# A change to a kernel

A Trainium2 kernel in raw Bass. Each change is traced through the code before it is run; then its result is given, and at the end why.

## The inputs

From the reference program:

~~~python
kernel_name = 'mk_flamingo_gated_d2_seqx_r8_9461d8'
~~~

The reference program's inputs, by name, type and shape:

~~~text
x: float32 [32, 64, 128]
ctx_1024: float32 [32, 64, 128]
g_xattn: float32 [2]
g_ffn: float32 [2]
L0_xattn_gamma_x: float32 [128]
L0_xattn_beta_x: float32 [128]
L0_xattn_gamma_l: float32 [128]
L0_xattn_beta_l: float32 [128]
L0_xattn_Wq: float32 [128, 512]
L0_xattn_Wkv: float32 [128, 1024]
L0_xattn_Wo: float32 [512, 128]
L0_ffn_W_r: float32 [128, 128]
L0_ffn_W_k: float32 [128, 128]
L0_ffn_W_v: float32 [128, 128]
L0_ffn_mu_r: float32 [128]
L0_ffn_mu_k: float32 [128]
L1_ffn_router_w: float32 [8, 128]
L1_ffn_w1: float32 [8, 512, 128]
L1_ffn_b1: float32 [8, 512]
L1_ffn_w2: float32 [8, 128, 512]
L1_ffn_b2: float32 [8, 128]
~~~

## The kernel

This version passes the check below. Parts that the changes do not touch are left out, as marked.

~~~python
from contextlib import ExitStack
import numpy as np
import concourse.bass as bass
from concourse import mybir
FP32, FP16, BF16, I32 = mybir.dt.float32, mybir.dt.float16, mybir.dt.bfloat16, mybir.dt.int32
ALU, ACT, AXL = mybir.AluOpType, mybir.ActivationFunctionType, mybir.AxisListType
B, T, D = 32, 64, 128
TB = 2
NT = B // TB
EPS = 1e-5
H0, HD0 = 8, 64
NP = H0 // 2
INNER = H0 * HD0
H1, HD1 = 16, 8
E, F = 8, 512
FC = F // 128
REG = B * T + 128
NULL = E * REG
TOK = B * T
# ... lines 20 to 27 stand in the diff
UP_BANKS = (2, 3, 6, 7)
RSQRT_MAGIC = 0x5F3759DF
class Steps:
    def __init__(self, eng, sem):
        self.eng, self.sem, self.base, self.n = eng, sem, 0, 0
    def at(self, base):
        self.base, self.n = base, 0
    def done(self, instruction):
        self.n += 1
        return instruction.then_inc(self.sem, 1)
    def wait(self, but=0):
        self.eng.wait_ge(self.sem, self.base + self.n - but)
# ... lines 40 to 48 left out
    for half in range(2):
        o, i = slice(half_d * half, half_d * (half + 1)), slice(half_d * (1 - half), half_d * (2 - half))
        st.done(g.tensor_tensor(out=ht[:, :, o], in0=hs[:, :, i], in1=sin[:, o].unsqueeze(1).to_broadcast([128, n, half_d]), op=ALU.mult))
    st.wait()
    st.done(g.tensor_tensor(out=hd, in0=hs, in1=cos[:, :].unsqueeze(1).to_broadcast([128, n, HD1]), op=ALU.mult))
    st.wait()
    st.done(g.tensor_tensor(out=dst, in0=dst, in1=tmp, op=ALU.add))
    st.wait()
def slots(eng, body, table=None, ahead=0):
    def four(i, last=False):
# ... lines 59 to 65 left out
    with eng.Fori(1, SLOTS // 4 - 1) as i:
        four(i)
    four(SLOTS // 4 - 1, True)
# ... lines 69 to 78 stand in the diff
def after(k, n):
    return not isinstance(k, int) or k >= n
def program(nc, a, out):
    ctx = ExitStack()
    with ctx:
        def sb(name, shape, dt=FP32):
            return ctx.enter_context(nc.sbuf_tensor(name, shape, dt))
        def sem(name):
            return ctx.enter_context(nc.semaphore(name))
        joint = sb("joint", [128, B * D])
        x_res = sb("x_res", [128, NT * D])
        gates = sb("gates", [128, 4])
        tanh_g = sb("tanh_g", [128, 4])
        ident = sb("ident", [128, 128])
        ident_h = sb("ident_h", [128, 128], FP16)
        ident_b = sb("ident_b", [128, 128], BF16)
        ones_f = sb("ones_f", [128, 1])
        ones_h = sb("ones_h", [128, 1], FP16)
        stat4 = sb("stat4", [128, 2, NT, 6])
        mv4 = sb("mv4", [128, 2, NT, 2])
# ... lines 99 to 105 stand in the diff
        cos1 = sb("cos1", [128, 8])
        sin1 = sb("sin1", [128, 8])
        q_ext = sb("q_ext", [128, H1, 8], FP16)
# ... lines 109 to 114 stand in the diff
        b1_raw = sb("b1_raw", [E * FC, 128])
        b1T = sb("b1T", [128, E * FC])
        b2_row = sb("b2_row", [1, E * D])
        ones_row = sb("ones_row", [1, 128])
        tri = sb("tri", [128, 128], FP16)
# ... lines 120 to 128 left out
        def sb0(name, shape, dt=FP32):
            return early.enter_context(nc.sbuf_tensor(name, shape, dt))
# ... lines 131 to 159 left out
        prob = sb0("prob", [128, 2, H0, TB, T])
        prob_s = sb0("prob_s", [128, 2, 2, H0, TB, T], FP16)
        y_odd = sb0("y_odd", [128, D])
        rden = sb0("rden", [128, 2, H0])
# ... lines 164 to 171 stand in the diff
        v1_s = sb0("v1_s", [128, 2, NT * D], FP16)
        q1_s = sb0("q1_s", [128, 2, NT * D], FP16)
        q_st = sb0("q_st", [128, 2, H1, 4, 8], FP16)
# ... lines 175 to 185 stand in the diff
        w1_s = sb0("w1_s", [128, 2, E * FC * 128], FP16)
        w2T = sb0("w2T", [128, E * FC * D])
        top = sb0("top", [128, RT, 8])
        rs = sb0("rs", [128, 8, RT])
        picked = sb0("picked", [128, RT, E], FP16)
        slot_at = sb0("slot_at", [128, 2, NT], I32)
        count = sb0("count", [128, 2, E])
# ... lines 193 to 204 left out
        def over(k, *shape):
            n = int(np.prod(shape))
            at = spent[k]
            spent[k] += n
            assert spent[k] <= E * FC * D
# ... lines 210 to 217 stand in the diff
        rows = over(1, 4, ROW)
        hid = w1_raw[:, 0:16, :].rearrange("p (j c) f -> p j c f", c=FC)
        y_out = over(1, 4, D)
        rows_d = nc.dram_tensor("rows_by_expert", (NULL + 128, ROW), FP32, kind="Internal").ap()
        y_d = nc.dram_tensor("results", (2 * TOK + (E + 1) * 128 + SLOTS * 128, D), FP32, kind="Internal").ap()
        bank = [ctx.enter_context(nc.psum_tensor(f"bank{i}", [128, 512], FP32)) for i in range(8)]
        s = {}
        for name in (
            "consts_in weights_in x_in0 x_in1 x_in2 x_in3 x_res_in out_done ident_up select_up vec_step pool_step q_zero tanh_ready "
# ... lines 227 to 237 stand in the diff
            s[name] = sem(name)
        block = ctx.enter_context(nc.Block())
        @block.sync
        def _(sp):
# ... lines 242 to 248 left out
            for t, dst in ((a["L0_xattn_gamma_x"], gamma_j[0:64, :]), (a["L0_xattn_gamma_l"], gamma_j[64:128, :]),
                           (a["L0_xattn_beta_x"], beta_j[0:64, :]), (a["L0_xattn_beta_l"], beta_j[64:128, :])):
                sp.dma_start(dst, t.partition_broadcast(64)).then_inc(s["consts_in"], 16)
# ... lines 252 to 256 left out
            sp.dma_start(x_res[:, :].rearrange("p (n d) -> p n d", d=D), tok).then_inc(s["x_res_in"], 16)
            for n, name in enumerate(("L0_ffn_W_r", "L0_ffn_W_k", "L0_ffn_W_v")):
                sp.dma_start(ffn_raw[:, n, :], a[name]).then_inc(s["ffn_in"], 16)
            for n, name in enumerate(("L0_ffn_mu_r", "L0_ffn_mu_k")):
                sp.dma_start(mix_w[:, n:n + 1], a[name].rearrange("(d a) -> d a", a=1)).then_inc(s["ffn_in"], 16)
            for t, dst in (("cos1", cos1[:, :]), ("sin1", sin1[:, :]), ("q_ext", q_ext[:, :, :]), ("k_ext", k_ext[:, :, :])):
                sp.dma_start(dst, a[t]).then_inc(s["c_consts"], 16)
            sp.dma_start(ctx_tok[:, :].rearrange("p (n d) -> p n d", d=D),
                         a["ctx_1024"].rearrange("(n b) t d -> (b t) n d", b=TB)).then_inc(s["kv_in"], 16)
# ... lines 266 to 276 left out
            for e in range(E):
                at = sp.value_load(per_ei[0:1, 1, e:e + 1], min_val=0, max_val=NULL - 128)
# ... lines 279 to 281 left out
            def load_rows(k, j, _):
                at = sp.value_load(tab_i[0:1, bass.ds(k, 1)], min_val=0, max_val=NULL)
# ... lines 284 to 303 left out
        def _(pool):
# ... lines 305 to 385 left out
            g.tensor_tensor(out=v1_s[:, 1], in0=ctx_tok[:, :], in1=v1_s[:, 0], op=ALU.subtract).then_inc(s["c_kv"], 1)
# ... lines 387 to 391 left out
            def stack_k(t, u):
                if not (isinstance(t, int) and t < 2):
                    pool.wait_ge(s["c_turn"], t - 1)
                for n, j in enumerate((0, 0, 1)):
                    i = cast(k_st[:, u, :, n, :], heads_of(k1_s, t, j), [128, H1, 8])
                i.then_inc(s["c_st"], 1)
            def stack_q(t, u):
                if not (isinstance(t, int) and t < 2):
                    pool.wait_ge(s["c_turn2"], t - 1)
                for n, j in enumerate((0, 1, 0)):
                    cast(q_st[:, u, :, n, :], heads_of(q1_s, t, j), [128, H1, 8])
                g.memset(q_st[:, u, :, 3, 4:5], 0.0).then_inc(s["c_q"], 1)
            def blocks_v(t, u):
# ... lines 405 to 411 left out
                i.then_inc(s["c_v"], 1)
# ... lines 413 to 415 left out
            pool.wait_ge(s["c_qs"], 1)
# ... lines 417 to 420 left out
            def turn1(t, u):
                if not isinstance(t, int) or t + 3 < NT:
                    stack_k(t + 3, 1 - u)
                if not isinstance(t, int) or t + 1 < NT:
# ... lines 425 to 433 stand in the diff
            turn1(0, 0)
            turn1(1, 1)
            pool.wait_ge(s["c_qs"], 2)
# ... lines 437 to 450 stand in the diff
                pool.wait_ge(s["e_out"], k + 1)
                if not isinstance(k, int) or k + 2 < SLOTS:
# ... lines 453 to 460 left out
        def _(act):
# ... lines 462 to 468 left out
            g.activation(wvT[:, :, :], bank[6][:, :].rearrange("p (a d) -> p a d", d=D), ACT.Copy).then_inc(s["wv_copied"], 1)
            for half in range(2):
                act.wait_ge(s["wvo_mm"], half + 1)
                g.activation(wvo[:, half:H0:2, :], bank[4 + half][:, :].rearrange("p (a d) -> p a d", d=D),
                             ACT.Copy).then_inc(s["wvo_up"], 1)
            act.wait_ge(s["q_zero"], 1)
            def x_turned(t, u):
                act.wait_ge(s["a_turn"], t + 1)
                g.activation(xT[:, u], bank[2][:, 0:256].bitcast(FP16).rearrange("p (h b k) -> p h b k", h=2, b=TB),
                             ACT.Copy).then_inc(s["a_xT"], 1)
# ... lines 479 to 493 left out
            def exps(t, u, b):
                act.wait_ge(s["a_sT"], TB * t + b + 1)
                g.activation(prob[:, u, :, b, :], bank[6 + b][:, :].rearrange("p (h q) -> p h q", h=H0), ACT.Exp,
                             scale=HD0 ** -0.5).then_inc(s["a_exp"], 1)
# ... lines 498 to 501 left out
            def nmax_out(t, u):
                act.wait_ge(s["a_nturn"], t + 1)
                g.activation(nmaxT[:, u, :], bank[3][0:8, 64:128].bitcast(BF16), ACT.Copy).then_inc(s["a_nmaxT"], 1)
# ... lines 505 to 533 left out
            with act.Fori(1, NT // 2 - 1) as i:
                turn(2 * i, 0)
                turn(2 * i + 1, 1)
# ... lines 537 to 554 stand in the diff
            for gi in range(NG):
# ... lines 556 to 561 stand in the diff
                if gi >= 2:
                    act.wait_ge(s["b_v"], gi - 1)
                g.activation(act_k[:, u], bank[4][:, :], ACT.Relu).then_inc(s["b_relu"], 1)
                act.wait_ge(s["b_relu"], gi + 1)
                g.activation(act_k[:, u], act_k[:, u], ACT.Square).then_inc(s["b_sq"], 1)
                act.wait_ge(s["b_r"], gi + 1)
                if gi >= 2:
                    act.wait_ge(s["b_x2"], gi - 1)
# ... lines 570 to 575 stand in the diff
                if not (isinstance(t, int) and t < 2):
                    act.wait_ge(s["c_sT"], t - 1)
                    act.wait_ge(s["c_kbd"], t - 1)
                g.activation(kT1[:, u], pt[:, 0], ACT.Copy).then_inc(s["c_k_out"], 1)
                g.activation(qT1[:, u], pt[:, 1], ACT.Copy).then_inc(s["c_q1_out"], 1)
# ... lines 581 to 588 stand in the diff
                    act.wait_ge(s["c_pl"], t - 1)
                    act.wait_ge(s["c_pv"], t - 1)
                for half in range(2):
                    c = slice(512 * half, 512 * half + 512)
                    i = g.activation(p1[:, u, c], bank[4 + half][:, :], ACT.Exp, scale=HD1 ** -0.5)
# ... lines 594 to 602 stand in the diff
                    k_q1_out(t + 2, u)
# ... lines 604 to 609 stand in the diff
                    zT_chunks[0] += 1
                    act.wait_ge(s["r_zT"], zT_chunks[0])
                    g.activation(zTr[:, at * D:(at + n) * D], bank[7][:, 0:n * D], ACT.Copy).then_inc(s["r_zTs"], 1)
            def route_exp(r):
# ... lines 614 to 623 stand in the diff
                    act.wait_ge(s["e_y"], k - 3)
                for c in range(FC):
                    i = g.activation(hid[:, j, c], bank[UP_BANKS[j]][:, c * 128:(c + 1) * 128], ACT.Gelu,
                                     bias=b1T[:, bass.ds(expert[j] * FC + c, 1)])
                i.then_inc(s["e_hid"], 1)
            act.wait_ge(s["r_exps"], 1)
            slots(act, gelus, experts_i)
        @block.vector
        def _(vec):
            g = nc.vector
            st = Steps(vec, s["vec_step"])
            def rsqrt(y, v, tmp, out_sem=None):
                half, sq, bits = tmp
# ... lines 637 to 657 left out
            var, y, h, sq, bits, w = (nwt[:, i, :] for i in range(6))
# ... lines 659 to 662 left out
            hi = slice(64, 128)
# ... lines 664 to 691 left out
            for hl in range(2):
                src = wk_s[:, hl, :].rearrange("p (h a d) -> p h a d", a=2, d=HD0 // 2)
                dst = wkr_s[:, hl, :].rearrange("p (h a d) -> p h a d", a=2, d=HD0 // 2)
# ... lines 695 to 728 left out
            def residual(t, u):
# ... lines 730 to 732 left out
                for h in range(H0):
# ... lines 734 to 736 left out
                    dst = y_odd[:, :] if h % 2 else xr
# ... lines 738 to 753 left out
            def mean_var(first, count, k):
                st.wait()
                for t in range(first, first + count):
                    st.done(g.bn_aggr(mv4[:, k, t, :], stat4[:, k, t, :]))
# ... lines 758 to 791 left out
            st.at(n0 + per * NT - 1)
            def rstd(k, first, count):
                st.wait()
                var, y, h, sq, bits = (nwt4[:, k, n, first:first + count] for n in range(5))
# ... lines 796 to 831 stand in the diff
                st.done(g.scalar_tensor_tensor(out=recept[:, u], in0=recept[:, u], scalar=1.0, in1=bank[6][:, :], op0=ALU.add, op1=ALU.mult))
                st.wait()
                xr = x_res[:, gi * GT * D:(gi + 1) * GT * D]
                g.scalar_tensor_tensor(out=xr, in0=recept[:, u], scalar=half_g[:, 0:1], in1=xr, op0=ALU.mult, op1=ALU.add).then_inc(s["b_x2"], 1)
            def weights_low(k):
# ... lines 837 to 850 stand in the diff
                st.wait()
# ... lines 852 to 880 stand in the diff
                for i in range(4):
                    r = slice(32 * i, 32 * i + 32)
                    last = g.tensor_copy(dst[r, u, :, :, i, :].rearrange("p g b k -> p (g b) k"),
                                         src[r, u].rearrange("p g (b k) -> p (g b) k", b=TB))
                last.then_inc(ready, 1)
            def k_blocks(t, u):
                vec.wait_ge(s["c_k_out"], t + 1)
                blocks(t, u, kT1, k_bd, s["c_kbd"])
            def max1(t, u):
                vec.wait_ge(s["c_s"], t + 1)
                vec.wait_ge(s["c_turn"], t + 1)
                for half in range(2):
# ... lines 893 to 903 stand in the diff
            def output1(t, u):
                vec.wait_ge(s["c_pv"], t + 1)
                pv = bank[6][:, 0:272].rearrange("p (a b e) -> p a b e", a=H1 // 2, b=TB)
# ... lines 907 to 914 left out
                st.wait()
                xr = x_res[:, bass.ds(t * D, D)]
# ... lines 917 to 923 stand in the diff
            def before(t):
                return n1 + extra[0] + (per1 * t - per1 if not isinstance(t, int) or t else 0)
            def turn1(t, u):
                st.at(before(t))
                more = not isinstance(t, int) or t + 1 < NT
                if more:
                    k_blocks(t + 1, 1 - u)
                if not isinstance(t, int) or t:
                    output1(t - 1, 1 - u)
                if more:
                    max1(t + 1, 1 - u)
                if not isinstance(t, int) or t:
# ... lines 936 to 962 stand in the diff
            def prefix(src, spare, n):
                dst, other = spare
                cols = lambda x, lo, hi: x[:, :, lo:hi] if len(x.shape) == 3 else x[:, lo:hi]
                step = 1
                while step < n:
# ... lines 968 to 970 left out
                    src, dst, other = dst, other, dst
                    step *= 2
                return src
            def route_gates(r):
                first, n = ROUTED[r]
                vec.wait_ge(s["r_log"], r + 1)
                lg, above, equal, run, run2, ex, gates_ = (rt[:, k, 0:ROUTED[r][1]] for k in range(7))
                st.done(g.tensor_copy(lg, bank[7][:, 0:n * E].rearrange("p (j e) -> p j e", e=E)))
                st.wait()
                for j in range(n):
                    st.done(g.max(top[:, j], lg[:, j]))
                st.wait()
                m1 = top[:, 0:n, 0:1].to_broadcast([128, n, E])
                m2 = top[:, 0:n, 1:2].to_broadcast([128, n, E])
                g.tensor_tensor(out=ex, in0=lg, in1=m1, op=ALU.subtract).then_inc(s["r_less"], 1)
                st.done(g.tensor_tensor(out=above, in0=lg, in1=m2, op=ALU.is_gt))
                st.done(g.tensor_tensor(out=equal, in0=lg, in1=m2, op=ALU.is_equal))
                st.wait()
                counted = prefix(equal, (run, run2), E)
                st.done(g.tensor_reduce(out=rs[:, 0, 0:n], in_=above, axis=AXL.X, op=ALU.add))
                st.wait()
                st.done(g.tensor_scalar(out=rs[:, 0, 0:n], in0=rs[:, 0, 0:n], scalar1=-1.0, scalar2=2.0, op0=ALU.mult, op1=ALU.add))
                st.wait()
                st.done(g.tensor_tensor(out=counted, in0=counted, in1=rs[:, 0, 0:n].unsqueeze(2).to_broadcast([128, n, E]), op=ALU.is_le))
                st.wait()
                st.done(g.tensor_tensor(out=equal, in0=equal, in1=counted, op=ALU.mult))
                st.wait()
                st.done(g.tensor_tensor(out=above, in0=above, in1=equal, op=ALU.add))
                st.wait()
                g.tensor_copy(picked[:, 0:n, :], above).then_inc(s["r_pick"], 1)
            def route_weights(r):
                above, ex, gates_ = (rt[:, k, 0:ROUTED[r][1]] for k in (1, 5, 6))
                n = ROUTED[r][1]
                vec.wait_ge(s["r_pick"], r + 1)
                vec.wait_ge(s["r_exp"], r + 1)
                st.done(g.tensor_tensor(out=ex, in0=ex, in1=above, op=ALU.mult))
                st.wait()
                st.done(g.tensor_reduce(out=rs[:, 1, 0:n], in_=ex, axis=AXL.X, op=ALU.add))
                st.wait()
                st.done(g.reciprocal(rs[:, 2, 0:n], rs[:, 1, 0:n]))
                st.wait()
                st.done(g.tensor_scalar(out=rs[:, 2, 0:n], in0=rs[:, 2, 0:n], scalar1=tanh_g[:, 3:4], scalar2=None, op0=ALU.mult))
                st.wait()
                st.done(g.tensor_tensor(out=gates_, in0=ex, in1=rs[:, 2, 0:n].unsqueeze(2).to_broadcast([128, n, E]), op=ALU.mult))
            def route_slots(r):
                at, n = ROUTED[r]
# ... lines 1017 to 1019 left out
                first, total = region[:, :], count[:, (r + 1) % 2]
                here = bank[7][:, RT * E:RT * E + E]
                if r:
                    first = per_e[:, 0]
# ... lines 1024 to 1047 left out
                g.tensor_copy(slot_at[:, 1, at:at + n], rs[:, 5, 0:n]).then_inc(s["r_slots"], 1)
            def tables():
# ... lines 1050 to 1060 left out
                at = lambda x: x.unsqueeze(1).to_broadcast([128, SLOTS, E])
# ... lines 1062 to 1065 left out
                first, row, gap = (tab[:, k] for k in range(3))
# ... lines 1067 to 1084 left out
                g.tensor_copy(tab_i[:, :], row).then_inc(s["r_tab"], 1)
# ... lines 1086 to 1088 left out
                for n in reversed(range(DIGITS - 1)):
                    st.wait()
                    st.done(g.scalar_tensor_tensor(out=digits, in0=digits, scalar=float(E), in1=digit(n), op0=ALU.mult, op1=ALU.add))
                st.wait()
                g.tensor_copy(experts_i[:, :], digits).then_inc(s["r_exps"], 1)
# ... lines 1094 to 1111 stand in the diff
                if after(k, 2):
                    vec.wait_ge(s["e_up"], k - 1)
                g.tensor_copy(rT[:, j % 2], bank[j % 2][:, 0:128].bitcast(FP16).rearrange("p (h k) -> p h k", h=2)).then_inc(s["e_xT"], 1)
                if after(k, 4):
                    vec.wait_ge(s["e_out"], k - 3)
                g.tensor_tensor(out=y_row[:, j:j + 1], in0=rows[:, j, D:D + 1], in1=null_off[:, bass.ds(k, 1)], op=ALU.add).then_inc(s["e_ex"], 1)
# ... lines 1118 to 1130 left out
            vec.wait_ge(s["r_tab"], 1)
# ... lines 1132 to 1135 left out
            for gi in range(NG):
# ... lines 1137 to 1139 left out
                g.tensor_tensor(out=x_res[:, c], in0=x_res[:, c], in1=joint[:, c], op=ALU.add).then_inc(s["f_half"], 1)
                vec.wait_ge(s["f_half"], gi + 1)
                g.tensor_tensor(out=x_res[:, c], in0=x_res[:, c], in1=joint[:, NT * D + gi * GT * D:NT * D + (gi + 1) * GT * D],
                                op=ALU.add).then_inc(s["f_x"], 1)
        @block.tensor
        def _(pe):
# ... lines 1146 to 1167 left out
            def product(dst, w, x, cols):
                for n, (i, j) in enumerate(((0, 0), (0, 1), (1, 0))):
                    last = g.matmul(dst, w[:, i, cols], x[j], start=n == 0, stop=n == 2)
# ... lines 1171 to 1214 left out
            def attend(t, u):
                for b in range(TB):
                    pe.wait_ge(s["a_pl"], TB * t + b + 1)
                    for n, (i, j) in enumerate(((0, 0), (0, 1), (1, 0))):
                        last = g.matmul(bank[6 + b][:, :], x_s[:, u, i, b, :], prob_s[:, u, j, :, b, :], start=n == 0, stop=n == 2)
# ... lines 1220 to 1269 left out
            pe.wait_ge(s["ffn_in"], 80)
# ... lines 1271 to 1275 left out
            g.transpose(bank[3][:, 416:416 + E], rw_raw[:, :], ident[0:E, 0:E]).then_inc(s["ffn_turned"], 1)
            pe.wait_ge(s["ffn_wT_up"], 1)
            def z_turn(gi, u):
                pe.wait_ge(s["b_z"], gi + 1)
                if gi:
                    pe.wait_ge(s["b_zTs"], gi)
                for j in range(GT):
# ... lines 1283 to 1296 stand in the diff
                if gi:
                    pe.wait_ge(s["b_x2"], gi)
# ... lines 1299 to 1305 stand in the diff
                    pe.wait_ge(s["d_ws"], k - 1)
                    if k - 2 < E:
# ... lines 1308 to 1324 left out
            def turn_kq(t, u):
                pe.wait_ge(s["c_st"], t + 1)
                pe.wait_ge(s["c_q"], t + 1)
                if not (isinstance(t, int) and t == 0):
                    pe.wait_ge(s["c_q1_out"], t)
# ... lines 1330 to 1334 left out
                i.then_inc(s["c_turn"], 1)
            def scores1(t, u):
                pe.wait_ge(s["c_kbd"], t + 1)
                pe.wait_ge(s["c_q1_out"], t + 1)
                if not (isinstance(t, int) and t == 0):
                    pe.wait_ge(s["c_max"], t)
# ... lines 1341 to 1343 left out
                                     qT1[:, u, k, 64 * b:64 * b + 64], k_bd[:, u, k, b].rearrange("p i k -> p (i k)"), start=True, stop=True)
                i.then_inc(s["c_s"], 1)
# ... lines 1346 to 1352 stand in the diff
                i.then_inc(s["c_turn2"], 1)
            def scores1_t(t, u):
                pe.wait_ge(s["c_qbd"], t + 1)
# ... lines 1356 to 1361 left out
                i.then_inc(s["c_sT"], 1)
            def attend1(t, u):
                pe.wait_ge(s["c_pl"], t + 1)
                pe.wait_ge(s["c_v"], t + 1)
                if not (isinstance(t, int) and t == 0):
                    pe.wait_ge(s["c_x3"], t)
                for p in range(H1 // 2):
                    for n, (i, j) in enumerate(((0, 0), (0, 1), (1, 0))):
                        last = g.matmul(bank[6][:, p * 34:p * 34 + 34], p1_s[:, u, i, p * 128:(p + 1) * 128],
                                        v_bd[:, u, j, p].rearrange("p b e -> p (b e)"), start=n == 0, stop=n == 2)
                last.then_inc(s["c_pv"], 1)
            pe.wait_ge(s["b_x2"], NG)
# ... lines 1374 to 1379 left out
            def turn1(t, u):
                more = not isinstance(t, int) or t + 1 < NT
                if more:
                    scores1(t + 1, 1 - u)
                if not isinstance(t, int) or t + 2 < NT:
                    turn_kq(t + 2, u)
                if more:
                    turn_q2(t + 1, 1 - u)
                attend1(t, u)
                if more:
                    scores1_t(t + 1, 1 - u)
            zT_chunks = [0]
            def route_logits(r):
                n = ROUTED[r][1]
                pe.wait_ge(s["r_z"], r + 1)
                if r:
                    pe.wait_ge(s["r_slots"], r)
                for at in range(0, n, 4):
# ... lines 1398 to 1404 stand in the diff
                for j in range(n):
                    i = g.matmul(bank[7][:, j * E:(j + 1) * E], zTr[:, j * D:(j + 1) * D], rwT[:, :], start=True, stop=True)
                i.then_inc(s["r_log"], 1)
            def route_ranks(r):
                n = ROUTED[r][1]
                pe.wait_ge(s["r_pick"], r + 1)
                flat = picked[:, 0:n, :].rearrange("p j e -> p (j e)")
                g.matmul(bank[7][:, 0:n * E], tri[:, :], flat, start=True, stop=False)
                for k in range(1, n):
                    g.matmul(bank[7][:, k * E:n * E], ones_sq[:, :], flat[:, 0:(n - k) * E], start=False, stop=k == n - 1)
# ... lines 1415 to 1424 stand in the diff
                    pe.wait_ge(s["e_xT"], k - 1)
                r16 = rows[:, j, 0:D].bitcast(FP16)
                for hl in range(2):
                    i = g.transpose(bank[j % 2][:, 0:128].bitcast(FP16)[:, hl * 128:(hl + 1) * 128], r16[:, hl * 128:(hl + 1) * 128], ident_h[:, :])
# ... lines 1429 to 1438 left out
            def down(k, j, expert):
# ... lines 1440 to 1442 left out
                dst = bank[4 + j % 2][:, 0:D]
# ... lines 1444 to 1447 left out
            pe.wait_ge(s["r_exps"], 1)
# ... lines 1449 to 1470 left out
        return (np.arange(T, dtype=f32)[:, None] * inv[None, :]).astype(f32)
# ... lines 1472 to 1513 left out
~~~

## The check

Each version is built for the chip and then run in the instruction-level simulator with its race detector on. The run must end, and the outputs must be finite and agree with the reference within bounds. A version can fail by a data race, a semaphore race, a deadlock, NaN or inf, wrong values, a read of memory that it has not written, or a refusal by the build. The simulator fills memory that was never written with NaN and refuses most reads of bytes that still belong to an earlier tile. The race detector takes semaphore waits and drains, with what follows from them, as order. Queue order serves between TensorE's matmuls and transposes, except in the row-tile case below; on another engine it does not order a compute instruction's write after an earlier compute instruction's read, whatever the distance. It also counts as data races, when nothing orders them, two engines on one PSUM bank and 32-partition quadrant, reads included; two matmuls from different row tiles of one tiling mode into one bank and quadrant; and two Pool instructions in which different Q7 cores both read or both write the same 16 partitions, the cores being counted from each operand's start partition. A wait on an engine's compute instruction covers its earlier compute instructions. Most reads of SBUF or PSUM bytes last written under another tensor's name are refused, padding included.

## Change 1, to the kernel above

~~~diff
--- before.py
+++ after.py
@@ -20,8 +20,8 @@
 DIGITS = 6
 SLOTS = 40
 ROW = D + 2
-ROUTED = ((0, 6), (6, 6), (12, 4))
-RT = 6
+ROUTED = ((0, 10), (10, 6))
+RT = 10
 GT = 4
 NG = NT // GT
 K_PAIRS = ((2, 4), (3, 5), (0, 0), (1, 1))
@@ -69,10 +69,12 @@
 def turns_and_routes(eng, turn, routes):
     turn(0, 0)
     turn(1, 1)
-    with eng.Fori(1, 3) as i:
+    if 2 in routes:
+        routes[2]()
+    with eng.Fori(1, 5) as i:
         turn(2 * i, 0)
         turn(2 * i + 1, 1)
-    for t in range(6, NT):
+    for t in range(10, NT):
         if t in routes:
             routes[t]()
         turn(t, t % 2)
@@ -99,7 +101,7 @@
         nwt4 = sb("nwt4", [128, 2, 5, NT])
         mix_w = sb("mix_w", [128, 4])
         ffn_raw = sb("ffn_raw", [128, 3, D])
-        ffn_wT = sb("ffn_wT", [128, 3, D])
+        ffn_wT = sb("ffn_wT", [128, 5, D])
         half_g = sb("half_g", [128, 1])
         z = sb("z", [128, 2, GT * D])
         own_row = sb("own_row", [128, TB], FP16)
@@ -109,6 +111,7 @@
         k_ext = sb("k_ext", [128, H1, 8], FP16)
         ctx_tok = sb("ctx_tok", [128, NT * D])
         half_w = NT // 2 * D
+        zTr, z_all = joint[:, 0:RT * D], joint[:, 2 * half_w:2 * half_w + RT * D]
         k_f, k_tmp, q_f, q_tmp = (joint[:, k * half_w:(k + 1) * half_w] for k in range(4))
         w1_raw = sb("w1_raw", [128, E * FC, D])
         w2_raw = sb("w2_raw", [128, E, F])
@@ -164,8 +167,7 @@
         ax = sb0("ax", [128, 2, H0, TB, T])
         early.close()
         early = ExitStack()
-        zT = sb0("zT", [128, 2, GT * TB, T + 1])
-        mixed = sb0("mixed", [128, 2, 2, GT * TB, T])
+        zT = sb0("zT", [128, 2, 2, GT * TB, T])
         act_k = sb0("act_k", [128, 2, GT * D])
         recept = sb0("recept", [128, 2, GT * D])
         k1_s = sb0("k1_s", [128, 2, NT * D], FP16)
@@ -175,11 +177,10 @@
         k_st = sb0("k_st", [128, 2, H1, 4, 8], FP16)
         v_bd = sb0("v_bd", [128, 2, 2, H1 // 2, TB, 17], FP16)
         qT1 = sb0("qT1", [128, 2, 4, 128], FP16)
-        qT2 = sb0("qT2", [128, 2, 4, 128], FP16)
         kT1 = sb0("kT1", [128, 2, 4, 128], FP16)
         q_bd = sb0("q_bd", [128, 2, 4, TB, 4, T], FP16)
         k_bd = sb0("k_bd", [128, 2, 4, TB, 4, T], FP16)
-        p1 = mixed[:, :, :, :, :].rearrange("p u a b q -> p u (a b q)")
+        p1 = sb0("p1", [128, 2, H1 * T])
         p1_s = sb0("p1_s", [128, 2, 2, H1 * T], FP16)
         rden1 = sb0("rden1", [128, 2, H1 // 2, TB])
         o1 = sb0("o1", [128, 2, D])
@@ -210,8 +211,7 @@
             axes = "abc"[:len(shape)]
             flat = (w1_raw, w2_raw)[k][:, :, :].rearrange("p a b -> p (a b)")[:, at:at + n]
             return flat.rearrange("p (" + " ".join(axes) + ") -> p " + " ".join(axes), **dict(zip(axes[1:], shape[1:])))
-        row_buf = [over(r // 2, 2, n, ROW) for r, (_, n) in enumerate(ROUTED)]
-        zTr = over(1, RT * D)
+        row_buf = [over(r, 2, n, ROW) for r, (_, n) in enumerate(ROUTED)]
         rt = over(1, 14, RT, E)
         big = over(0, 2, SLOTS, E)
         tab = over(0, 3, SLOTS)
@@ -227,11 +227,11 @@
             "w_split wv_turned wv_copied wvo_mm wvo_up stats_up "
             "a_norm a_split a_turn a_xT a_proj a_projq a_q a_qk a_rope a_k a_kb a_s a_nmax a_nturn a_nmaxT "
             "a_sT a_exp a_ph a_pl a_den a_rden a_ax a_axs a_y a_x1 "
-            "ffn_in ffn_turned ffn_wT_up zT_zero half_up b_z b_zT b_zTs b_mix b_k b_r b_tanh b_relu b_sq b_v b_x2 "
-            "c_consts kv_in c_vh c_kv c_own c_ext c_zero c_ln c_qs c_q c_st c_v c_turn c_k_out c_q1_out c_kbd c_s c_max c_turn2 c_q2_out c_qbd c_sT "
+            "ffn_in ffn_turned ffn_wT_up mix_up b_ln b_z b_zT b_zTs b_k b_r b_tanh b_relu b_sq b_v b_x2 "
+            "c_consts kv_in c_vh c_kv c_own c_ext c_zero c_rstd c_ln c_qs c_q c_st c_v c_turn c_k_out c_q1_out c_kbd c_s c_max c_turn2 c_qbd c_sT "
             "c_exp c_ph c_pl c_pv c_o c_x3 "
             "moe_in moe_in2 d_w d_wl d_ws moe_consts pads_up "
-            "r_z r_zT r_zTs r_log r_less r_exp r_pick r_rank r_slots r_sent r_tab r_exps r_pad "
+            "r_rstd r_z r_high r_zT r_zTs r_log r_less r_exp r_pick r_rank r_slots r_sent r_tab r_exps r_pad "
             "e_row0 e_row1 e_row2 e_row3 e_turn e_xT e_ex e_gate e_up e_hid e_y e_out e_sent0 e_sent1 e_sent2 e_sent3 "
             "f_y0 f_y1 f_y2 f_y3 f_half f_x"
         ).split():
@@ -425,9 +425,9 @@
                     blocks_v(t + 1, 1 - u)
                 if not isinstance(t, int) or t + 3 < NT:
                     stack_q(t + 3, 1 - u)
-            def send_rows(r, js):
+            def send_rows(r):
                 pool.wait_ge(s["r_slots"], r + 1)
-                for j in js:
+                for j in range(ROUTED[r][1]):
                     for c in range(2):
                         g.indirect_dma_start(rows_d, bass.IndirectOffsetOnAxis(ap=slot_at[:, c, ROUTED[r][0] + j:ROUTED[r][0] + j + 1], axis=0),
                                              row_buf[r][:, c, j, :], None).then_inc(s["r_sent"], 16)
@@ -437,14 +437,10 @@
             with pool.Fori(1, 6) as i:
                 turn1(2 * i, 0)
                 turn1(2 * i + 1, 1)
-            turn1(12, 0)
-            send_rows(0, range(0, 2))
-            turn1(13, 1)
-            send_rows(0, range(2, 4))
-            turn1(14, 0)
-            send_rows(0, range(4, 6))
-            send_rows(1, range(0, 6))
-            send_rows(2, range(0, 4))
+            for t in range(12, NT - 1):
+                turn1(t, t % 2)
+            send_rows(0)
+            send_rows(1)
             def weight_out(k, j):
                 g.tensor_tensor(out=y_gate[:, j:j + 1], in0=rows[:, j, D + 1:D + 2], in1=ones_f[:, :], op=ALU.mult).then_inc(s["e_gate"], 1)
             def send(k, j, _):
@@ -537,18 +533,41 @@
             turn(NT - 2, 0, 1)
             turn(NT - 1, 1, 0)
             act.wait_ge(s["ffn_turned"], 1)
-            g.activation(ffn_wT[:, :, :], bank[3][:, 0:384].rearrange("p (a d) -> p a d", d=D), ACT.Copy)
+            act.wait_ge(s["mix_up"], 1)
+            for n in range(4):
+                g.activation(ffn_wT[:, n, :], bank[3][:, (n % 2) * D:(n % 2 + 1) * D], ACT.Copy, scale=mix_w[:, n:n + 1])
+            g.activation(ffn_wT[:, 4, :], bank[3][:, 2 * D:3 * D], ACT.Copy)
             g.activation(b1T[:, :], bank[3][:, 384:384 + E * FC], ACT.Copy)
             g.activation(rwT[:, :], bank[3][:, 416:416 + E], ACT.Copy).then_inc(s["ffn_wT_up"], 1)
             def z_out(gi, u):
                 act.wait_ge(s["b_zT"], gi + 1)
                 if gi >= 2:
-                    act.wait_ge(s["b_mix"], gi - 1)
-                g.activation(zT[:, u, :, 1:T + 1], bank[2][:, :].rearrange("p (b q) -> p b q", q=T), ACT.Copy).then_inc(s["b_zTs"], 1)
+                    act.wait_ge(s["b_r"], gi - 1)
+                zz = bank[2][:, :].rearrange("p (b q) -> p b q", q=T)
+                g.activation(zT[:, u, 0], zz, ACT.Copy)
+                g.activation(zT[:, u, 1, :, 1:T], zz[:, :, 0:T - 1], ACT.Copy).then_inc(s["b_zTs"], 1)
             def weights_out(k):
                 act.wait_ge(s["d_w"], k + 1)
                 dst = w1_s[:, 0, :] if k < E else w2T[:, :]
                 g.activation(dst[:, F * (k % E):F * (k % E + 1)], bank[k % 2][:, :], ACT.Copy).then_inc(s["d_ws"], 1)
+            def normalize(k, first, count, dst):
+                for j in range(count):
+                    t = first + j
+                    i = g.activation(dst[:, j * D:(j + 1) * D], x_res[:, t * D:(t + 1) * D], ACT.Identity,
+                                     scale=nwt4[:, k, 1, t:t + 1], bias=nwt4[:, k, 0, t:t + 1])
+                return i
+            def ffn_head(gi):
+                if gi >= 2:
+                    act.wait_ge(s["b_zT"], gi - 1)
+                normalize(0, GT * gi, GT, z[:, gi % 2]).then_inc(s["b_z"], 1)
+            def queries_norm(half):
+                act.wait_ge(s["c_rstd"], half + 1)
+                if half:
+                    act.wait_ge(s["c_qs"], half)
+                normalize(1, half * (NT // 2), NT // 2, q_f).then_inc(s["c_ln"], 1)
+            act.wait_ge(s["b_ln"], 1)
+            ffn_head(0)
+            ffn_head(1)
             z_out(0, 0)
             act.wait_ge(s["kv_in"], 16)
             g.activation(v1_s[:, 0], ctx_tok[:, :], ACT.Copy).then_inc(s["c_vh"], 1)
@@ -556,6 +575,8 @@
                 u = gi % 2
                 if gi + 1 < NG:
                     z_out(gi + 1, 1 - u)
+                if gi + 2 < NG:
+                    ffn_head(gi + 2)
                 weights_out(4 * gi)
                 weights_out(4 * gi + 1)
                 act.wait_ge(s["b_k"], gi + 1)
@@ -570,6 +591,8 @@
                 g.activation(recept[:, u], bank[5][:, :], ACT.Tanh, scale=0.5).then_inc(s["b_tanh"], 1)
                 weights_out(4 * gi + 2)
                 weights_out(4 * gi + 3)
+                if gi == 2:
+                    queries_norm(0)
             def k_q1_out(t, u):
                 act.wait_ge(s["c_turn"], t + 1)
                 pt = bank[0][:, :].bitcast(FP16).rearrange("p (a g k) -> p a g k", a=2, g=4)
@@ -581,8 +604,12 @@
             def q2_out(t, u):
                 act.wait_ge(s["c_turn2"], t + 1)
                 if not (isinstance(t, int) and t < 2):
-                    act.wait_ge(s["c_qbd"], t - 1)
-                g.activation(qT2[:, u], bank[1][:, 0:256].bitcast(FP16).rearrange("p (g k) -> p g k", g=4), ACT.Copy).then_inc(s["c_q2_out"], 1)
+                    act.wait_ge(s["c_sT"], t - 1)
+                turned = bank[1][:, 0:256].bitcast(FP16).rearrange("p (g b k) -> p (g b) k", g=4, b=TB)
+                for i in range(4):
+                    r = slice(32 * i, 32 * i + 32)
+                    last = g.activation(q_bd[r, u, :, :, i, :].rearrange("p g b k -> p (g b) k"), turned[r], ACT.Copy)
+                last.then_inc(s["c_qbd"], 1)
             def exp1(t, u):
                 act.wait_ge(s["c_sT"], t + 1)
                 if not (isinstance(t, int) and t < 2):
@@ -594,9 +621,11 @@
                 i.then_inc(s["c_exp"], 1)
                 act.wait_ge(s["c_exp"], t + 1)
                 g.activation(p1_s[:, u, 0], p1[:, u], ACT.Copy).then_inc(s["c_ph"], 1)
+            act.wait_ge(s["c_zero"], 2)
             k_q1_out(0, 0)
             q2_out(0, 0)
             k_q1_out(1, 1)
+            queries_norm(1)
             def turn1(t, u):
                 exp1(t, u)
                 if not isinstance(t, int) or t + 2 < NT:
@@ -604,6 +633,17 @@
                 if not isinstance(t, int) or t + 1 < NT:
                     q2_out(t + 1, 1 - u)
             zT_chunks = [0]
+            def route_rows(r):
+                first, n = ROUTED[r]
+                act.wait_ge(s["r_rstd"], r + 1)
+                if r:
+                    act.wait_ge(s["r_log"], r)
+                else:
+                    act.wait_ge(s["c_qs"], 2)
+                normalize(0, first, n, z_all).then_inc(s["r_z"], 1)
+                act.wait_ge(s["r_z"], r + 1)
+                g.activation(row_buf[r][:, 0, :, 0:D // 2].bitcast(FP16), z_all[:, 0:n * D].rearrange("p (j d) -> p j d", d=D), ACT.Copy)\
+                 .then_inc(s["r_high"], 1)
             def route_turned(r):
                 for at in range(0, ROUTED[r][1], 4):
                     n = min(4, ROUTED[r][1] - at)
@@ -614,10 +654,10 @@
                 act.wait_ge(s["r_less"], r + 1)
                 x = rt[:, 5, 0:ROUTED[r][1]]
                 g.activation(x, x, ACT.Exp).then_inc(s["r_exp"], 1)
-            turns_and_routes(act, turn1, {8: lambda: route_turned(0), 9: lambda: route_exp(0),
-                                          14: lambda: route_turned(1), 15: lambda: route_exp(1)})
-            route_turned(2)
-            route_exp(2)
+            turns_and_routes(act, turn1, {11: lambda: route_rows(0), 12: lambda: route_turned(0), 13: lambda: route_exp(0)})
+            route_rows(1)
+            route_turned(1)
+            route_exp(1)
             def gelus(k, j, expert):
                 act.wait_ge(s["e_up"], k + 1)
                 if after(k, 4):
@@ -796,36 +836,17 @@
                 st.done(g.tensor_scalar(out=var, in0=mv4[:, k, first:first + count, 1], scalar1=EPS, scalar2=None, op0=ALU.add))
                 rsqrt(y, var, (h, sq, bits))
                 st.wait()
-            def normalize(k, first, count, dst):
-                for j in range(count):
-                    t = first + j
-                    i = g.tensor_scalar(out=dst[:, j * D:(j + 1) * D], in0=x_res[:, t * D:(t + 1) * D],
-                                        scalar1=mv4[:, k, t, 0:1], scalar2=nwt4[:, k, 1, t:t + 1], op0=ALU.subtract, op1=ALU.mult)
-                return i
+                return g.scalar_tensor_tensor(out=var, in0=mv4[:, k, first:first + count, 0], scalar=-1.0, in1=y, op0=ALU.mult, op1=ALU.mult)
             vec.wait_ge(s["ffn_in"], 80)
             st.done(g.tensor_scalar(out=mix_w[:, 2:4], in0=mix_w[:, 0:2], scalar1=-1.0, scalar2=1.0, op0=ALU.mult, op1=ALU.add))
             st.done(g.tensor_scalar(out=half_g[:, :], in0=tanh_g[:, 2:3], scalar1=0.5, scalar2=None, op0=ALU.mult))
-            st.done(g.memset(zT[:, :, :, 0:1], 0.0))
+            for u in range(2):
+                i = g.memset(zT[:, u, 1, :, 0:1], 0.0)
+            i.then_inc(s["mix_up"], 1)
             vec.wait_ge(s["a_x1"], NT)
             stats(NT - 1, 0)
             mean_var(0, NT, 0)
-            rstd(0, 0, NT)
-            def ffn_head(gi, u):
-                if gi >= 2:
-                    vec.wait_ge(s["b_zT"], gi - 1)
-                normalize(0, GT * gi, GT, z[:, u]).then_inc(s["b_z"], 1)
-            def ffn_mix(gi, u):
-                vec.wait_ge(s["b_zTs"], gi + 1)
-                if gi >= 2:
-                    vec.wait_ge(s["b_r"], gi - 1)
-                now, prev = zT[:, u, :, 1:T + 1], zT[:, u, :, 0:T]
-                for j in range(2):
-                    st.done(g.tensor_scalar(out=mixed[:, u, j], in0=prev, scalar1=mix_w[:, 2 + j:3 + j], scalar2=None, op0=ALU.mult))
-                st.wait()
-                for j in range(2):
-                    i = g.scalar_tensor_tensor(out=mixed[:, u, j], in0=now, scalar=mix_w[:, j:j + 1], in1=mixed[:, u, j],
-                                               op0=ALU.mult, op1=ALU.add)
-                i.then_inc(s["b_mix"], 1)
+            rstd(0, 0, NT).then_inc(s["b_ln"], 1)
             def ffn_tail(gi, u):
                 vec.wait_ge(s["b_v"], gi + 1)
                 vec.wait_ge(s["b_tanh"], gi + 1)
@@ -837,14 +858,15 @@
                 vec.wait_ge(s["d_ws"], k + 1)
                 c = slice(F * k, F * (k + 1))
                 g.tensor_tensor(out=w1_s[:, 1, c], in0=bank[k % 2][:, :], in1=w1_s[:, 0, c], op=ALU.subtract).then_inc(s["d_wl"], 1)
-            def queries_half(half):
-                first, c = half * (NT // 2), slice(half * half_w, (half + 1) * half_w)
+            def queries_stats(half):
+                first = half * (NT // 2)
                 vec.wait_ge(s["b_x2"], (half + 1) * NG // 2)
                 for t in range(first, first + NT // 2):
                     stats(t, 1)
                 mean_var(first, NT // 2, 1)
-                rstd(1, first, NT // 2)
-                normalize(1, first, NT // 2, q_f).then_inc(s["c_ln"], 1)
+                rstd(1, first, NT // 2).then_inc(s["c_rstd"], 1)
+            def queries_rotate(half):
+                c = slice(half * half_w, (half + 1) * half_w)
                 vec.wait_ge(s["c_ln"], half + 1)
                 rotate(g, st, q_f, q_tmp, q_f, sin1, cos1)
                 st.done(g.tensor_copy(q1_s[:, 0, c], q_f))
@@ -852,29 +874,27 @@
                 g.tensor_tensor(out=q1_s[:, 1, c], in0=q_f, in1=q1_s[:, 0, c], op=ALU.subtract).then_inc(s["c_qs"], 1)
                 vec.wait_ge(s["c_qs"], half + 1)
             vec.wait_ge(s["c_consts"], 64)
-            ffn_head(0, 0)
+            vec.wait_ge(s["c_zero"], 1)
+            st.done(g.memset(own_row[:, :], 0.0))
+            st.wait()
+            for b in range(TB):
+                r = slice(64 * b, 64 * b + 64)
+                i = g.memset(own_row[r, b:b + 1], 1.0)
+                for u in range(2):
+                    st.done(g.memset(v_bd[r, u, 0, :, b, 16], 1.0))
+            i.then_inc(s["c_own"], 1)
             for gi in range(NG):
-                if gi + 1 < NG:
-                    ffn_head(gi + 1, (gi + 1) % 2)
-                ffn_mix(gi, gi % 2)
+                if gi == 2:
+                    ffn_tail(1, 1)
+                    queries_stats(0)
                 for k in range(4 * gi, 4 * gi + 4):
                     if k < E:
                         weights_low(k)
-                if gi:
+                if gi in (1, 3):
                     ffn_tail(gi - 1, (gi - 1) % 2)
-                if gi == NG // 2:
-                    queries_half(0)
-                    vec.wait_ge(s["c_zero"], 1)
-                    st.done(g.memset(own_row[:, :], 0.0))
-                    st.wait()
-                    for b in range(TB):
-                        r = slice(64 * b, 64 * b + 64)
-                        i = g.memset(own_row[r, b:b + 1], 1.0)
-                        for u in range(2):
-                            st.done(g.memset(v_bd[r, u, 0, :, b, 16], 1.0))
-                    i.then_inc(s["c_own"], 1)
+            queries_rotate(0)
             ffn_tail(NG - 1, (NG - 1) % 2)
-            queries_half(1)
+            queries_stats(1)
             st.wait()
             vec.wait_ge(s["c_zero"], 2)
             def blocks(t, u, src, dst, ready):
@@ -893,11 +913,6 @@
                     i = g.tensor_reduce(out=q_st[:, u, 8 * half:8 * half + 8, 3, 4], in_=bank[2 + half][:, :].rearrange("p (h k) -> p h k", k=T),
                                         axis=AXL.X, op=ALU.max, negate=True)
                 i.then_inc(s["c_max"], 1)
-            def q_blocks(t, u):
-                vec.wait_ge(s["c_q2_out"], t + 1)
-                if not (isinstance(t, int) and t < 2):
-                    vec.wait_ge(s["c_sT"], t - 1)
-                blocks(t, u, qT2, q_bd, s["c_qbd"])
             def p_low(t, u):
                 vec.wait_ge(s["c_ph"], t + 1)
                 g.tensor_tensor(out=p1_s[:, u, 1], in0=p1[:, u], in1=p1_s[:, u, 0], op=ALU.subtract).then_inc(s["c_pl"], 1)
@@ -917,7 +932,6 @@
                 g.scalar_tensor_tensor(out=xr, in0=o1[:, u], scalar=tanh_g[:, 1:2], in1=xr, op0=ALU.mult, op1=ALU.add).then_inc(s["c_x3"], 1)
             k_blocks(0, 0)
             max1(0, 0)
-            q_blocks(0, 0)
             n1 = st.base + st.n
             per1 = 5 + 1
             extra = [0]
@@ -936,27 +950,21 @@
                     vec.wait_ge(s["c_x3"], t)
                     stats(t - 1, 0)
                 p_low(t, u)
-                if more:
-                    q_blocks(t + 1, 1 - u)
-            z_all = z[:, :, :].rearrange("p a b -> p (a b)")
             def piece(t, f, *args):
                 def run():
                     st.at(before(t))
                     f(*args)
                     extra[0] += st.n
                 return run
+            def route_stats(r):
+                first, n = ROUTED[r]
+                mean_var(first, n, 0)
+                rstd(0, first, n).then_inc(s["r_rstd"], 1)
             def route_rows(r):
-                first, n = ROUTED[r]
-                if r:
-                    vec.wait_ge(s["r_log"], r)
-                mean_var(first, n, 0)
-                rstd(0, first, n)
-                normalize(0, first, n, z_all).then_inc(s["r_z"], 1)
-                vec.wait_ge(s["r_z"], r + 1)
+                n = ROUTED[r][1]
+                vec.wait_ge(s["r_high"], r + 1)
                 zz = z_all[:, 0:n * D].rearrange("p (j d) -> p j d", d=D)
                 hi, lo = (row_buf[r][:, 0, :, k * (D // 2):(k + 1) * (D // 2)].bitcast(FP16) for k in range(2))
-                st.done(g.tensor_copy(hi, zz))
-                st.wait()
                 st.done(g.tensor_tensor(out=lo, in0=zz, in1=hi, op=ALU.subtract))
                 st.wait()
                 st.done(g.tensor_copy(row_buf[r][:, 1, :, 0:D], row_buf[r][:, 0, :, 0:D]))
@@ -1094,18 +1102,17 @@
             vec.wait_ge(s["moe_consts"], 80)
             vec.wait_ge(s["pads_up"], 1)
             g.tensor_copy(pad_rows[:, :, D:D + 1], pad_at[:, :].unsqueeze(2)).then_inc(s["pads_up"], 1)
-            turns_and_routes(vec, turn1, {7: piece(7, route_rows, 0), 9: piece(9, route_gates, 0), 10: piece(10, route_weights, 0),
-                                          11: piece(11, route_slots, 0), 13: piece(13, route_rows, 1), 15: piece(15, route_gates, 1)})
+            turns_and_routes(vec, turn1, {2: piece(2, queries_rotate, 1), 11: piece(11, route_stats, 0), 12: piece(12, route_rows, 0),
+                                          13: piece(13, route_gates, 0), 14: piece(14, route_weights, 0), 15: piece(15, route_slots, 0)})
             st.at(before(NT))
-            route_weights(1)
-            route_slots(1)
             output1(NT - 1, 1)
             vec.wait_ge(s["c_x3"], NT)
             stats(NT - 1, 0)
-            route_rows(2)
-            route_gates(2)
-            route_weights(2)
-            route_slots(2)
+            route_stats(1)
+            route_rows(1)
+            route_gates(1)
+            route_weights(1)
+            route_slots(1)
             tables()
             def rows_out(k, j):
                 vec.wait_ge(s["e_turn"], k + 1)
@@ -1283,14 +1290,16 @@
                     i = g.transpose(bank[2][:, j * D:(j + 1) * D], z[:, u, j * D:(j + 1) * D], ident[:, :])
                 i.then_inc(s["b_zT"], 1)
             def keys_receptance(gi, u):
-                pe.wait_ge(s["b_mix"], gi + 1)
+                pe.wait_ge(s["b_zTs"], gi + 1)
                 if gi:
                     pe.wait_ge(s["b_relu"], gi)
                     pe.wait_ge(s["b_tanh"], gi)
-                g.matmul(bank[4][:, :], ffn_wT[:, 1, :], mixed[:, u, 1].rearrange("p b q -> p (b q)"), start=True, stop=True).then_inc(s["b_k"], 1)
+                now, before = (zT[:, u, n].rearrange("p b q -> p (b q)") for n in range(2))
+                g.matmul(bank[4][:, :], ffn_wT[:, 1, :], now, start=True, stop=False)
+                g.matmul(bank[4][:, :], ffn_wT[:, 3, :], before, start=False, stop=True).then_inc(s["b_k"], 1)
                 for j in range(GT):
-                    i = g.matmul(bank[5][:, j * D:(j + 1) * D], mixed[:, u, 0].rearrange("p b q -> p (b q)")[:, j * D:(j + 1) * D],
-                                 ffn_wT[:, 0, :], start=True, stop=True)
+                    for n, x in enumerate((now, before)):
+                        i = g.matmul(bank[5][:, j * D:(j + 1) * D], x[:, j * 128:(j + 1) * 128], ffn_wT[:, 2 * n, :], start=n == 0, stop=n == 1)
                 i.then_inc(s["b_r"], 1)
             def values(gi, u):
                 pe.wait_ge(s["b_sq"], gi + 1)
@@ -1299,7 +1308,7 @@
                 else:
                     pe.wait_ge(s["a_axs"], TB * NT)
                 for j in range(GT):
-                    i = g.matmul(bank[6][:, j * D:(j + 1) * D], act_k[:, u, j * D:(j + 1) * D], ffn_wT[:, 2, :], start=True, stop=True)
+                    i = g.matmul(bank[6][:, j * D:(j + 1) * D], act_k[:, u, j * D:(j + 1) * D], ffn_wT[:, 4, :], start=True, stop=True)
                 i.then_inc(s["b_v"], 1)
             def weights_turn(k):
                 if k >= 2:
@@ -1346,7 +1355,7 @@
             def turn_q2(t, u):
                 pe.wait_ge(s["c_max"], t + 1)
                 if not (isinstance(t, int) and t == 0):
-                    pe.wait_ge(s["c_q2_out"], t)
+                    pe.wait_ge(s["c_qbd"], t)
                 for k in range(4):
                     i = g.transpose(bank[1][:, 0:256].bitcast(FP16)[:, k * 128:(k + 1) * 128],
                                     q_st[:, u, 4 * k:4 * k + 4].rearrange("p h c e -> p (h c e)"), ident_h[:, :])
@@ -1398,7 +1407,7 @@
                     if at:
                         pe.wait_ge(s["r_zTs"], zT_chunks[0])
                     for j in range(at, min(at + 4, n)):
-                        i = g.transpose(bank[7][:, (j - at) * D:(j - at + 1) * D], z[:, :, :].rearrange("p a b -> p (a b)")[:, j * D:(j + 1) * D], ident[:, :])
+                        i = g.transpose(bank[7][:, (j - at) * D:(j - at + 1) * D], z_all[:, j * D:(j + 1) * D], ident[:, :])
                     i.then_inc(s["r_zT"], 1)
                     zT_chunks[0] += 1
                 pe.wait_ge(s["r_zTs"], zT_chunks[0])
@@ -1415,10 +1424,9 @@
                 for j in range(n):
                     i = g.matmul(bank[7][:, RT * E:RT * E + E], ones_sq[:, :], picked[:, j, :], start=j == 0, stop=j == n - 1)
                 i.then_inc(s["r_rank"], 1)
-            turns_and_routes(pe, turn1, {8: lambda: route_logits(0), 10: lambda: route_ranks(0), 14: lambda: route_logits(1)})
+            turns_and_routes(pe, turn1, {12: lambda: route_logits(0), 14: lambda: route_ranks(0)})
+            route_logits(1)
             route_ranks(1)
-            route_logits(2)
-            route_ranks(2)
             def turn_rows(k, j):
                 pe.wait_ge(s[f"e_row{j}"], 16 * (k // 4 + 1) if isinstance(k, int) else 4 * (k - j) + 16)
                 if after(k, 2):
~~~

### Trace

1. Diff, in order.
- `ROUTED` becomes two groups (10, 6), `RT` 10; `turns_and_routes` adds an optional `routes[2]` and loops `Fori(1, 5)`, so turns 2 to 9.
- `ffn_wT` gets 5 slices; `zTr` and `z_all` become views of `joint`.
- `zT` becomes [128, 2, 2, 8, 64]; `mixed` and `qT2` go; `p1` is its own tensor; `row_buf` uses one `over` pool per group.
- Semaphores `mix_up b_ln c_rstd r_rstd r_high` come; `zT_zero half_up b_mix c_q2_out` go.
- Pool: `send_rows` runs after all turns.
- ACT: scaled weight copies, double `z_out`, all normalizing, `q_bd` written from bank 1, fp16 high rows.
- Vector: the matching work goes; `queries_half` is split; `own_row`/`v_bd` setup comes earlier; new route schedule.
- PE: two accumulated matmuls per receptance/key product, `c_qbd` for `c_q2_out`, new routes.

2. Folded mixing. `ffn_wT[:, n, :]` takes bank 3 slice `n % 2` scaled by `mix_w[:, n:n + 1]`: slices 0..3 are r·mu_r, k·mu_k, r·(1-mu_r), k·(1-mu_k), slice 4 is v. After the transpose the partition is the input channel, so a per-partition scale is the right axis. Keys use 1 with `now` and 3 with `before`; receptance 0 and 2; values 4. The algebra equals the old `mixed`. ACT reads `mix_w` after `mix_up`, on a later Vector instruction than the `mix_w` write, which covers it and the DMA waited through `ffn_in`. Vector reaches `mix_up` after phase-a work, and ACT has issued its last `turn(NT - 1, 1, 0)`, so there is no cycle.

3. Accumulation in banks 4 and 5. Does `start` for j=1 clear j=0's bits? Yes: the PSUM page of the Trainium skill says a first matmul clears bits over the whole bank and quadrants, but not data. Each j finishes both matmuls before the next starts, so nothing is lost.

4. `zT`. Column 0 of slot 1 is memset once per u; ACT writes `[1:T]` from `zz[:, :, 0:T - 1]` and all of slot 0. PE sees the memset through `mix_up`, ACT, `b_zTs`. Rewriting u at gi=2 waits `b_r >= 1`, PE's last reader of gi=0. The memset precedes the `a_x1` wait: can it hit phase-a bytes still read by `residual`? `zT` spans the first 8192 bytes of the reopened stack; `prob` and `prob_s`, 8192 bytes each, precede `y_odd` and `rden`, so these lie at 16384 or more. Other phase-a readers precede the PE product that the last residual waits for, as far as printed.

5. FFN trips. ACT: heads 0 and 1 after `b_ln`; in trip 0 `z_out(1)`, head 2 on `b_zT >= 1`; in trip 1 head 3 on `b_zT >= 2`; none afterward. `z[:, u]` is thus not overwritten before its transpose. Vector: gi=0 lows 0..3; gi=1 lows 4..7 and tail 0; gi=2 tail 1 and `queries_stats(0)`, whose `b_x2 >= 2` is met; gi=3 tail 2; then rotate 0, tail 3, stats 1. ACT's `queries_norm(0)` ends trip 2 and needs `c_rstd 1`, which needs only tails 0 and 1. ACT trip 3 needs `b_x2 >= 2`, already given. No cycle.

6. Early `vec.wait_ge(s["c_zero"], 1)`. Pool's zeroing lines are left out. The printed `c_kv` on Pool needs `c_vh`, which ACT issues after `z_out(0, 0)`; that needs `b_z`, now made by ACT, and `b_ln`, already issued by Vector. Nothing printed ahead of `c_kv` makes Pool wait for a Vector step after this point. The wait also orders the `v_bd` ones after the zeroing.

7. Normalization values. `rstd` overwrites `var` with -mean·y after `st.wait()`; ACT computes x·y + that bias. Operands `nwt4[:, k, 1, t:t + 1]` and slot 0 are [128, 1], legal for ACT. The `b_ln`, `c_rstd` and `r_rstd` increments are on that last instruction and cover y.

8. `q_f` in `joint`. `queries_norm(1)` overwrites it after `c_qs >= 1`, on the last read of half 0. Rotation of half 1 waits `c_ln 2` and runs before turn 2. Pool waits for `c_qs 2` only after its turn 1, having stacked queries 0..4, so PE turn 1 (`turn_kq(3)`) is fed. ACT reaches `queries_norm(1)` after `k_q1_out(1, 1)`, which needs only first-half queries. `output1(0)` writes `x_res` after `c_pv`, which follows `c_ph` from ACT after that norm: ordered.

9. Counter arithmetic. `piece(2, ...)` adds to `extra` before the `Fori` bases are computed. Turn 0 has no counted step, turn 1 has 6, so `before(2)` = n1 + 6 fits. `before(16)` includes all pieces.

10. `q_bd` from ACT. Shape [32, 8, 64] both sides, partitions 32i to 32i, PSUM read. It waits `c_zero 2` before the first write and `c_sT >= t - 1` later, so `scores1_t(t - 2)` is done. `turn_q2(t)` waits `c_qbd >= t` before bank 1 is rewritten. Deadlock? In ACT turn t `exp1(t)` already needed `c_sT >= t + 1`; `turn_q2(t + 1)` precedes `attend1(t)` on PE and needs `c_max`, which Vector gives before `p_low(t)`. It moves. Banks 4/5: `scores1_t(t + 1)` follows `attend1(t)`, whose `c_pl` follows `exp1(t)`.

11. Routes. `stats(9)` runs in turn 10, so `route_stats(0)` before turn 11 has all ten tiles. ACT at 11 gives `r_z`, `r_high`; PE at 12 and ACT at 12 exchange chunks 4, 4, 2; Vector at 12 uses `r_high`, at 13 `r_log`, giving `r_less` to ACT at 13; PE ranks at 14 after `r_pick`; slots at 15. Every producer is at an earlier or equal boundary in compatible order. Group 1 follows all turns.

12. Reuse of `z_all` and `zTr`. `z_all` (columns 2048..3327) waits `c_qs 2`. For r=1 ACT waits `r_log 1` for PE, and Vector's `lo` read of r=0 precedes `r_rstd 2`; ACT's own high copy was waited by Vector through `r_high`. `zTr` (0..1279) covers `k_f`/`k_tmp`; printed key stacking follows Pool's rotation and leads through `c_st`, `c_turn` to ACT. Bank 7: ranks use columns 0..79, counts 80..87; `route_logits(1)` waits `r_slots 1`.

13. `over`: pool 0 is 2600 + 640 + 120 = 3360; pool 1 is 1560 + 1120 + 520 + 512 = 3712; both under 4096. `hid` overlaps `row_buf[0]`, whose DMAs still total 32 × 16 = 512 on `r_sent`; the waiting line is left out.

14. Space. Growth is 4032 - 2048 + 1024 + about 320 bytes, near 3.3 KB, with `p1` replacing `mixed` equally. Printed tensors sum to about 201,600 bytes against about 208 KiB; several are left out, so the total cannot be formed and a refusal stays possible.

15. Weighing: no printed line breaks an order or a count. The riskiest new access is ACT's `z_all` write over `q_f`, closed by `act.wait_ge(s["c_qs"], 2)` and, for r=1, `r_rstd` with `r_log`. Residual risks are space and the unseen Pool zeroing order. The forecast is a pass.

Verdict before the run: it passes the check (chance of passing: 75 in 100).

### Result

The version passed the check.

## Why change 1 passed

A near version deadlocked:

~~~text
DeadlockException: Deadlock detected!
simulate(): machine quiescent with 21 timeline(s) still parked — deadlock:
  core 0 I-1605: parked on SemWait { wait: SyncWait { sync_type: semaphore, id: 196, ant_name: Some("r_z"), wait_mode: sem_ge_imm, wait_value: Some(2), wait_reg: None }, receive_overhead_ns: 8 }
  core 0 I-3449: parked on SemWait { wait: SyncWait { sync_type: semaphore, id: 197, ant_name: Some("r_high"), wait_mode: sem_ge_imm, wait_value: Some(2), wait_reg: None }, receive_overhead_ns: 7 }
[cut]
~~~

From that version to this one:

~~~diff
--- before.py
+++ after.py
@@ -641,5 +641,5 @@
                 else:
                     act.wait_ge(s["c_qs"], 2)
-                    normalize(0, first, n, z_all).then_inc(s["r_z"], 1)
+                normalize(0, first, n, z_all).then_inc(s["r_z"], 1)
                 act.wait_ge(s["r_z"], r + 1)
                 g.activation(row_buf[r][:, 0, :, 0:D // 2].bitcast(FP16), z_all[:, 0:n * D].rearrange("p (j d) -> p j d", d=D), ACT.Copy)\
~~~

The easiest break was in `route_rows` on ACT, which runs twice: once before turn 11 for group 0, once after all turns for group 1. `normalize(0, first, n, z_all).then_inc(s["r_z"], 1)` stands after the `if r: ... else: ...`, so both trips fill `z_all` and raise `r_z`, to 1 and then 2. The `if` only picks the wait that precedes it: `r_log` or `c_qs`.

In the near version that line sat inside the `else`. Group 0 raised `r_z` to 1; group 1 raised nothing. ACT's next line, `act.wait_ge(s["r_z"], r + 1)`, then asks for 2, as does PE's `pe.wait_ge(s["r_z"], r + 1)`. The message shows a wait on `r_z` for 2 (I-1605, likely one of these two; it names no engine). ACT never issues the copy that raises `r_high` to 2, so the wait for `r_high` 2 (I-3449, likely Vector's `vec.wait_ge(s["r_high"], r + 1)`, the only printed one) parks as well.

The deciding rule comes from the code and the message: a wait for `r + 1` needs one increment on every trip. What the near version would do on a chip was not run.

The trace in hindsight. The forecast was right. Steps 11 and 12 decided it: they place group 0's route producers before their consumers and order the reuse of `z_all`. The risk that the near version exposes, `r_z` reaching 2 on the second trip, was not counted; step 11 says only "Group 1 follows all turns".

One slip: step 13 gives all 32 DMAs on `r_sent` to `row_buf[0]`; 20 are its own and 12 are `row_buf[1]`'s, while the total of 512 is right. Recounted: the pools come to 3360 and 3712 of 4096, growth to 3328 bytes, the printed tensors to 201,566 bytes.

Steps 4, 6, 13 and 14 rested partly on left-out lines: phase-a readers, Pool's zeroing, the `r_sent` wait, unseen tensors. The pass settles the doubt about space at the build, and for the simulator those about zeroing order and the `hid` overlap.

To carry over. When a producer moves to another engine and its per-trip body has an `if`/`else` that chooses a wait, count its semaphore increments on each branch against every `r + 1` wait, its own engine's included.
